# Edge-biased sixteen-head attention of all rows over twenty key rows

A Trainium2 kernel in raw Bass, and a series of changes to it. Each change is traced through the code, then its result is given.

The kernel first folds the weights and the twenty key rows of each batch into `g_hi`, `g_lo`, `rep` and `vblk`, and splits the self weight into `ws_hi` and `ws_lo`. It then walks `G` groups of four 128-row tiles; each engine runs a peeled first turn, a `Fori` over the middle groups and a last turn. For tile `t` the tensor engine computes the logits of tile `t + 1`, transposes the weights of `t`, computes the self rows of `t + 1` and adds the values of `t`, while the scalar engine splits inputs, takes exponentials and copies PSUM, the vector engine does the edge bias, softmax and output, and Pool forms `xl`. The sync engine loads `x`, `xT` and `adj` and stores `outb`. Hand-written semaphores that only count up order everything, each wait target being linear in the group index.

## The inputs

The reference program's inputs, by name, type and shape:

~~~text
x: float32 [2, 2048, 512]
cond_1024: float32 [2, 512]
mask_BxSxSx11_ik0: int32 [2, 2048, 2048, 11]
L0_cond_W_self: float32 [512, 1024]
L0_cond_b_self: float32 [512]
L0_cond_w_bias: float32 [11]
L0_cond_b_bias: float32 []
L0_cond_Wq: float32 [2, 512, 512]
L0_cond_bq: float32 [2, 512]
L0_cond_Wk: float32 [2, 512, 512]
L0_cond_bk: float32 [2, 512]
L0_cond_Wout: float32 [2, 16, 32, 512]
L0_cond_bout: float32 [2, 512]
~~~

## The kernel

This version passes the check below.

~~~python
from contextlib import ExitStack
import concourse.bass as bass
from concourse import mybir
F32 = mybir.dt.float32
F32R = mybir.dt.float32r
I32 = mybir.dt.int32
ALU = mybir.AluOpType
ACT = mybir.ActivationFunctionType
AX_X = mybir.AxisListType.X
P = 128
B = 2
F = 512
H = 16
DH = F // H
NG = 20
ND = 2
L = 11
DM = ND * NG
HM = H * DM
HALF = HM // 2
KC = F // P
TPG = 4
HPG = 3
NB = (H + HPG - 1) // HPG
BK = HPG * DM
BF = HPG * DH
Z_ROW = BK
VB_Z = 2 * DM
VB_K = VB_Z + 4
NEG = -9000000000000000.0
HUGE = 3.0e38
SCALE = float(DH) ** -0.5
C_BSELF = 0
C_BQ = C_BSELF + KC
C_BK = C_BQ + ND * KC
C_Q = C_BK + ND * KC
C_WB = C_Q + KC * B
C_BB = C_WB + L
NCOLS = C_BB + 1
def build(nc, x, xT, x20, adj, wselfT, w1, wqT, wkT, woT, cols, bout, out):
    G = x.shape[0]
    GPB = G // B
    N20 = B * NG
    with ExitStack() as ctx:
        def sb(name, shape, dt=F32):
            return ctx.enter_context(nc.sbuf_tensor(name, shape, dt))
        def sem(name):
            return ctx.enter_context(nc.semaphore(name))
        def sems(name, n):
            return [sem(f"{name}{j}") for j in range(n)]
        wself_sb = sb("wself_sb", [P, 2 * KC, F])
        w1_sb = sb("w1_sb", [P, KC, F])
        wq_sb = sb("wq_sb", [P, ND, KC, F])
        wkwo_sb = sb("wkwo_sb", [P, ND, KC, F])
        cols_sb = sb("cols_sb", [P, NCOLS])
        ident = sb("ident", [P, P])
        ones = sb("ones", [P, P])
        x20_sb = sb("x20_sb", [N20, F])
        vcq = sb("vcq", [P, 2 * KC, N20 + B])
        z20 = sb("z20", [P, N20])
        s20T = sb("s20T", [P, KC, N20 + B + 1])
        keyblk = sb("keyblk", [P, ND * KC, B, 4, NG])
        qc = sb("qc", [P, ND * KC, B + 1])
        ws_hi = sb("ws_hi", [P, KC, F], F32R)
        ws_lo = sb("ws_lo", [P, KC, F], F32R)
        g_hi = sb("g_hi", [P, B, KC, HM], F32R)
        g_lo = sb("g_lo", [P, B, KC, HM], F32R)
        rep = sb("rep", [P, B, HM], F32R)
        rep_f = sb("rep_f", [P, HM])
        vblk = sb("vblk", [P, B, F])
        bout_sb = sb("bout_sb", [B + 1, ND, F])
        m_sb = sb("m_sb", [P, ND * KC, F])
        gc_hi = wq_sb[0:B + 1, 0, :, :].rearrange("p a b -> p (a b)")[:, 0:B * HM]\
            .rearrange("p (b n) -> p b n", b=B)
        gc_lo = wq_sb[0:B + 1, 1, :, :].rearrange("p a b -> p (a b)")[:, 0:B * HM]\
            .rearrange("p (b n) -> p b n", b=B)
        v_sb = w1_sb[0:N20, 0:ND, :]
        crow = w1_sb[0:B + 1, ND, :]
        m_flat = m_sb[:, :, :].rearrange("p a b -> p (a b)")
        logit = m_flat[:, 0:HM]
        expd = m_flat[:, HM:2 * HM]
        wT = m_flat[:, 2 * HM:2 * HM + NB * P]
        outb = m_flat[:, 2 * HM + NB * P:2 * HM + NB * P + 2 * F].rearrange("p (s n) -> p s n", s=2)
        xT_sb = sb("xT_sb", [P, TPG, KC, P])
        xh = sb("xh", [P, TPG, KC, P], F32R)
        xl = sb("xl", [P, TPG, KC, P], F32R)
        x_sb = sb("x_sb", [P, TPG, F])
        rowsum = sb("rowsum", [P, TPG])
        rs_junk = sb("rs_junk", [P, F])
        adj_sb = sb("adj_sb", [P, TPG, L, DM], I32)
        vb = sb("vb", [P, TPG, DM])
        cond = sb("cond", [P, TPG, DM])
        negvb = sb("negvb", [P, TPG, DM])
        cap_next = sb("cap_next", [P, TPG, DM])
        cap = sb("cap", [P, TPG, DM])
        vbn = sb("vbn", [P, TPG, P])
        vbT = sb("vbT", [P, 2, P], F32R)
        mx = sb("mx", [P, H * ND])
        den = sb("den", [P, H * ND])
        rden = sb("rden", [P, H * ND])
        w = sb("w", [P, NB, P])
        def ps(name, shape):
            return ctx.enter_context(nc.psum_tensor(name, shape, F32))
        lgP = ps("lgP", [P, 2, 512])
        outP = [ps("outP0", [P, 512]), ps("outP1", [P, 512])]
        trP = ps("trP", [P, 2, 512])
        auxP = [ps("auxP0", [P, 512]), ps("auxP1", [P, 512])]
        foldP = [lgP[:, 0, :], lgP[:, 1, :], outP[0][:, :], outP[1][:, :]]
        x20_in, cols_in, w1_in, bout_in = sem("x20_in"), sem("cols_in"), sem("w1_in"), sem("bout_in")
        wself_in = sems("wself_in", 2)
        wq_in, wk_in, wo_in = sems("wq_in", ND), sem("wk_in"), sem("wo_in")
        consts_ready, keyblk_zeroed, bout_zeroed = sem("consts_ready"), sem("keyblk_zeroed"), sem("bout_zeroed")
        vbn_set, w_set, vblk_zeroed = sem("vbn_set"), sem("w_set"), sem("vblk_zeroed")
        x20T_done, vcqx_ready, sum20_done, z20_ready, vcq_ready = (
            sem("x20T_done"), sem("vcqx_ready"), sem("sum20_done"), sem("z20_ready"), sem("vcq_ready"))
        s20_done, s20_ready = sem("s20_done"), sem("s20_ready")
        m_done, m_ready = sem("m_done"), sem("m_ready")
        k_done, key_ready, qc_done, qc_ready = sem("k_done"), sem("key_ready"), sem("qc_done"), sem("qc_ready")
        fold_done, fold_hi, fold_lo = sem("fold_done"), sem("fold_hi"), sem("fold_lo")
        v_done, v_ready, crow_done, crow_ready = sem("v_done"), sem("v_ready"), sem("crow_done"), sem("crow_ready")
        vblk_in, rep_in, rep_ready, rep_step = sem("vblk_in"), sem("rep_in"), sem("rep_ready"), sem("rep_step")
        ws_hi_ready, ws_lo_ready = sem("ws_hi_ready"), sem("ws_lo_ready")
        vb01_done, vb01_ready, vbT_ready = sem("vb01_done"), sem("vb01_ready"), sem("vbT_ready")
        xT_in, x_in = sems("xT_in", TPG), sems("x_in", TPG)
        adj_in, adj_used = sem("adj_in"), sem("adj_used")
        xh_ready, xl_ready, rowsum_ready, z_ready = sem("xh_ready"), sem("xl_ready"), sem("rowsum_ready"), sem("z_ready")
        vb_step, vb_ready, cap_ready = sem("vb_step"), sem("vb_ready"), sem("cap_ready")
        lg_done, self_done = sem("lg_done"), sems("self_done", TPG)
        masked, max_ready, shifted, exp_ready = sem("masked"), sem("max_ready"), sem("shifted"), sem("exp_ready")
        den_ready, rden_ready, w_ready = sem("den_ready"), sem("rden_ready"), sem("w_ready")
        tr_done, tr_copied = sem("tr_done"), sem("tr_copied")
        pv_done, fin_ready, stored = sem("pv_done"), sem("fin_ready"), sems("stored", 2)
        W_STEPS = 3
        TR_COPIES = 2
        VB_STEPS = L + 4
        def slot_of(i, k):
            return i + k // TPG, k % TPG
        def free(eng, s, n):
            if not (isinstance(n, int) and n <= 0):
                eng.wait_ge(s, n)
        block = ctx.enter_context(nc.Block())
        @block.sync
        def _(sp):
            sp.dma_start(x20_sb[:, :], x20).then_inc(x20_in, 16)
            sp.dma_start(cols_sb[:, :], cols).then_inc(cols_in, 16)
            for half in range(2):
                sp.dma_start(wself_sb[:, half * KC:(half + 1) * KC, :],
                             wselfT[half * F:(half + 1) * F, :].rearrange("(c p) n -> p c n", p=P))\
                    .then_inc(wself_in[half], 16)
            sp.dma_start(w1_sb[:, :, :], w1.rearrange("(c p) n -> p c n", p=P)).then_inc(w1_in, 16)
            for d in range(ND):
                sp.dma_start(wq_sb[:, d, :, :], wqT[d].rearrange("(c p) n -> p c n", p=P)).then_inc(wq_in[d], 16)
            for d in range(ND):
                sp.dma_start(wkwo_sb[:, d, :, :], wkT[d].rearrange("(c p) n -> p c n", p=P)).then_inc(wk_in, 16)
            sp.dma_start(adj_sb[:, :, :, :], adj[0]).then_inc(adj_in, 16)
            for k in range(2):
                sp.dma_start(xT_sb[:, k, :, :], xT[0, k]).then_inc(xT_in[k], 16)
                sp.dma_start(x_sb[:, k, :], x[0, k]).then_inc(x_in[k], 16)
            sp.wait_ge(bout_zeroed, 1)
            sp.dma_start(bout_sb[B:B + 1, :, :], bout).then_inc(bout_in, 16)
            sp.wait_ge(k_done, 1)
            for d in range(ND):
                sp.dma_start(wkwo_sb[:, d, :, :], woT[d].rearrange("(c p) n -> p c n", p=P)).then_inc(wo_in, 16)
            for k in range(2, TPG):
                sp.dma_start(xT_sb[:, k, :, :], xT[0, k]).then_inc(xT_in[k], 16)
                sp.dma_start(x_sb[:, k, :], x[0, k]).then_inc(x_in[k], 16)
            sp.wait_ge(fold_hi, KC * (KC + 1))
            sp.wait_ge(fold_lo, KC * (KC + 1))
            sp.wait_ge(rep_ready, 2)
            for b in range(B):
                for r, src in enumerate((gc_hi[b:b + 1, b, :], gc_lo[b:b + 1, b, :],
                                         gc_hi[B:B + 1, b, :], gc_lo[B:B + 1, b, :])):
                    sp.dma_start(rep[VB_Z + r:VB_Z + r + 1, b, :].bitcast(F32), src).then_inc(rep_in, 16)
            sp.wait_ge(v_ready, ND)
            sp.wait_ge(vblk_zeroed, 1)
            for b in range(B):
                for d in range(ND):
                    for j in range(HPG):
                        r = slice(j * DM + d * NG, j * DM + (d + 1) * NG)
                        sp.dma_start(vblk[r, b, :].rearrange("p (h n) -> p h n", n=DH)[:, j::HPG, :],
                                     v_sb[b * NG:(b + 1) * NG, d, :].rearrange("p (h n) -> p h n", n=DH)[:, j::HPG, :])\
                            .then_inc(vblk_in, 16)
            sp.wait_ge(crow_ready, 2)
            for b in range(B):
                sp.dma_start(vblk[Z_ROW:Z_ROW + 1, b, :], crow[b:b + 1, :]).then_inc(vblk_in, 16)
                sp.dma_start(vblk[Z_ROW + 1:Z_ROW + 2, b, :], crow[B:B + 1, :]).then_inc(vblk_in, 16)
            def turn(i, last):
                if not last:
                    sp.wait_ge(adj_used, i + 1)
                    sp.dma_start(adj_sb[:, :, :, :], adj[i + 1]).then_inc(adj_in, 16)
                for k in range(TPG):
                    if not last:
                        sp.wait_ge(xl_ready, TPG * i + k + 1)
                        sp.dma_start(xT_sb[:, k, :, :], xT[i + 1, k]).then_inc(xT_in[k], 16)
                    sp.wait_ge(fin_ready, TPG * i + k + 1)
                    sp.dma_start(out[i, k], outb[:, k % 2, :]).then_inc(stored[k % 2], 16)
                    if not last:
                        sp.dma_start(x_sb[:, k, :], x[i + 1, k]).then_inc(x_in[k], 16)
            turn(0, False)
            with sp.Fori(1, G - 1) as i:
                turn(i, False)
            turn(G - 1, True)
            for s in range(2):
                sp.wait_ge(stored[s], 16 * G * TPG // 2)
        @block.tensor
        def _(pe):
            def mm(o, a, b, start, stop):
                return nc.tensor.matmul(o, a, b, start=start, stop=stop, skip_group_check=True)
            pe.wait_ge(x20_in, 16)
            pe.wait_ge(consts_ready, 3)
            for c in range(KC):
                last = nc.tensor.transpose(auxP[0][:, c * N20:(c + 1) * N20], x20_sb[:, c * P:(c + 1) * P],
                                           ident[0:N20, 0:N20])
            last.then_inc(x20T_done, 1)
            pe.wait_ge(vcqx_ready, 2)
            for c in range(KC):
                last = mm(auxP[1][:, 0:N20], ones[:, :], vcq[:, c, 0:N20], c == 0, c == KC - 1)
            last.then_inc(sum20_done, 1)
            pe.wait_ge(vcq_ready, 2)
            pe.wait_ge(wself_in[0], 16)
            pe.wait_ge(wself_in[1], 16)
            for f in range(KC):
                for c in range(2 * KC):
                    last = mm(trP[:, 0, f * 64:f * 64 + N20 + B], wself_sb[:, c, f * P:(f + 1) * P],
                              vcq[:, c, :], c == 0, c == 2 * KC - 1)
            last.then_inc(s20_done, 1)
            pe.wait_ge(w1_in, 16)
            for d in range(ND):
                pe.wait_ge(wq_in[d], 16)
                for c in range(KC):
                    n = d * KC + c
                    if n >= 4:
                        pe.wait_ge(m_ready, n - 3)
                    for f in range(KC):
                        last = mm(foldP[n % 4], wq_sb[:, d, f, c * P:(c + 1) * P], w1_sb[:, f, :], f == 0, f == KC - 1)
                    last.then_inc(m_done, 1)
            pe.wait_ge(s20_ready, 3)
            pe.wait_ge(wk_in, 16 * ND)
            for d in range(ND):
                for c in range(KC):
                    n = d * KC + c
                    for f in range(KC):
                        last = mm(trP[:, 1, n * N20:(n + 1) * N20], wkwo_sb[:, d, f, c * P:(c + 1) * P],
                                  s20T[:, f, 0:N20], f == 0, f == KC - 1)
            last.then_inc(k_done, 1)
            for d in range(ND):
                for c in range(KC):
                    n = d * KC + c
                    for f in range(KC):
                        last = mm(auxP[0][:, n * 4:n * 4 + B + 1], wq_sb[:, d, f, c * P:(c + 1) * P],
                                  s20T[:, f, N20:N20 + B + 1], f == 0, f == KC - 1)
            last.then_inc(qc_done, 1)
            for f in range(KC):
                last = nc.tensor.transpose(auxP[1][0:B + 1, f * P:(f + 1) * P], s20T[:, f, N20:N20 + B + 1], ident[:, :])
            last.then_inc(crow_done, 1)
            pe.wait_ge(m_ready, ND * KC)
            pe.wait_ge(key_ready, 4)
            pe.wait_ge(qc_ready, 2)
            n = 0
            for c in range(KC):
                for ic in range(KC + 1):
                    if n >= 4:
                        pe.wait_ge(fold_hi, n - 3)
                        pe.wait_ge(fold_lo, n - 3)
                    for d in range(ND):
                        if ic < KC:
                            o, a = foldP[n % 4], m_sb[:, d * KC + c, ic * P:(ic + 1) * P]
                        else:
                            o, a = foldP[n % 4][0:B + 1], qc[:, d * KC + c, :]
                        o = o[:, 0:B * 4 * DM].rearrange("p (b h n) -> p b h n", b=B, h=4)[:, :, :, d * NG:(d + 1) * NG]
                        last = mm(o, a, keyblk[:, d * KC + c, :, :, :], d == 0, d == 1)
                    last.then_inc(fold_done, 1)
                    n += 1
            pe.wait_ge(wo_in, 16 * ND)
            pe.wait_ge(crow_ready, 2)
            for d in range(ND):
                for f in range(KC):
                    last = mm(auxP[d][0:N20, :], s20T[:, f, 0:N20], wkwo_sb[:, d, f, :], f == 0, f == KC - 1)
                last.then_inc(v_done, 1)
            pe.wait_ge(vb_ready, 1)
            pe.wait_ge(z_ready, 2)
            for k in range(2):
                last = nc.tensor.transpose(trP[:, 1, k * P:(k + 1) * P], vbn[:, k, :], ident[:, :])
            last.then_inc(vb01_done, 1)
            def logits(i, k, b, first=False):
                t = TPG * i + k
                pe.wait_ge(xh_ready, t + 1)
                pe.wait_ge(xl_ready, t + 1)
                free(pe, masked, t)
                if not first:
                    free(pe, vbT_ready, t - 1)
                s = k % TPG
                for c in range(KC):
                    for a, g in ((xh, g_hi), (xh, g_lo), (xl, g_hi)):
                        for h in range(2):
                            mm(lgP[:, h, 0:HALF], a[:, s, c, :], g[:, b, c, h * HALF:(h + 1) * HALF],
                               c == 0 and a is xh and g is g_hi, False)
                for h in range(2):
                    last = mm(lgP[:, h, 0:HALF], vbT[0:VB_K, k % 2, :], rep[0:VB_K, b, h * HALF:(h + 1) * HALF],
                              False, True)
                last.then_inc(lg_done, 1)
            def self_rows(i, k, first=False):
                t = TPG * i + k
                if not first:
                    free(pe, fin_ready, t - 1)
                s = k % TPG
                for c in range(KC):
                    for a, g in ((xh, ws_hi), (xh, ws_lo), (xl, ws_hi)):
                        last = mm(outP[k % 2][:, :], a[:, s, c, :], g[:, c, :],
                                  c == 0 and a is xh and g is ws_hi, False)
                last.then_inc(self_done[s], 1)
            def turned(i, k, ahead, end):
                t = TPG * i + k
                pe.wait_ge(w_ready, W_STEPS * t + W_STEPS)
                free(pe, tr_copied, TR_COPIES * t)
                if not end:
                    free(pe, vbT_ready, t)
                for e in range(NB):
                    last = nc.tensor.transpose(trP[:, e // 4, (e % 4) * P:(e % 4 + 1) * P], w[:, e, :], ident[:, :])
                if ahead:
                    i2, s2 = slot_of(i, k + 2)
                    pe.wait_ge(vb_ready, i2 + 1)
                    pe.wait_ge(z_ready, t + 3)
                    last = nc.tensor.transpose(trP[:, 1, 2 * P:3 * P], vbn[:, s2, :], ident[:, :])
                last.then_inc(tr_done, 1)
            def values(i, k, b):
                t = TPG * i + k
                pe.wait_ge(tr_copied, TR_COPIES * t + TR_COPIES)
                for e in range(NB):
                    n = min(BF, F - e * BF)
                    last = mm(outP[k % 2][:, e * BF:e * BF + n], wT[:, e * P:(e + 1) * P],
                              vblk[:, b, e * BF:e * BF + n], False, e == NB - 1)
                last.then_inc(pv_done, 1)
            pe.wait_ge(ws_hi_ready, 1)
            pe.wait_ge(ws_lo_ready, 1)
            pe.wait_ge(fold_hi, KC * (KC + 1))
            pe.wait_ge(fold_lo, KC * (KC + 1))
            pe.wait_ge(rep_in, 16 * 4 * B)
            pe.wait_ge(vb01_ready, 1)
            logits(0, 0, 0, first=True)
            self_rows(0, 0, first=True)
            pe.wait_ge(vblk_in, 16 * (B * ND * HPG + 2 * B))
            def turn(i, last):
                b = i // GPB
                for k in range(TPG):
                    more = not (last and k == TPG - 1)
                    if more:
                        i1, _ = slot_of(i, k + 1)
                        logits_next = (i, k + 1) if k + 1 < TPG else (i + 1, 0)
                        logits(*logits_next, logits_next[0] // GPB)
                    turned(i, k, not (last and k >= TPG - 2), last and k == TPG - 1)
                    if more:
                        self_rows(*logits_next)
                    values(i, k, b)
            turn(0, False)
            with pe.Fori(1, G - 1) as i:
                turn(i, False)
            turn(G - 1, True)
        @block.scalar
        def _(act):
            def split_hi(i, k):
                i2, s = slot_of(i, k)
                act.wait_ge(xT_in[s], 16 * i2 + 16)
                free(act, self_done[s], i2)
                nc.scalar.activation(xh[:, s, :, :], xT_sb[:, s, :, :], ACT.Copy).then_inc(xh_ready, 1)
                act.wait_ge(x_in[s], 16 * i2 + 16)
                free(act, rowsum_ready, TPG * i + k)
                nc.scalar.activation(rs_junk[:, :], x_sb[:, s, :], ACT.Copy,
                                     accum_out=rowsum[:, s:s + 1]).then_inc(rowsum_ready, 1)
            act.wait_ge(wself_in[0], 16)
            nc.scalar.activation(ws_hi[:, :, :], wself_sb[:, 0:KC, :], ACT.Copy).then_inc(ws_hi_ready, 1)
            for n in range(ND * KC):
                act.wait_ge(m_done, n + 1)
                nc.scalar.activation(m_sb[:, n, :], foldP[n % 4], ACT.Copy).then_inc(m_ready, 1)
            split_hi(0, 0)
            split_hi(0, 1)
            n = 0
            for c in range(KC):
                for ic in range(KC + 1):
                    act.wait_ge(fold_done, n + 1)
                    if ic < KC:
                        o, a = g_hi[:, :, ic, :], foldP[n % 4]
                    else:
                        o, a = gc_hi, foldP[n % 4][0:B + 1]
                    nc.scalar.activation(o[:, :, c * 4 * DM:(c + 1) * 4 * DM].bitcast(F32R),
                                         a[:, 0:B * 4 * DM].rearrange("p (b n) -> p b n", b=B),
                                         ACT.Copy, scale=SCALE).then_inc(fold_hi, 1)
                    n += 1
            for d in range(ND):
                act.wait_ge(v_done, d + 1)
                nc.scalar.activation(v_sb[:, d, :], auxP[d][0:N20, :], ACT.Copy).then_inc(v_ready, 1)
            act.wait_ge(vb01_done, 1)
            nc.scalar.activation(vbT[:, :, :], trP[:, 1, 0:2 * P].rearrange("p (s n) -> p s n", s=2), ACT.Copy)\
                .then_inc(vb01_ready, 1)
            def turn(i, last):
                for k in range(TPG):
                    t = TPG * i + k
                    ahead = not (last and k >= TPG - 2)
                    if ahead:
                        split_hi(i, k + 2)
                    act.wait_ge(shifted, t + 1)
                    free(act, w_ready, W_STEPS * t)
                    nc.scalar.activation(expd, logit, ACT.Exp).then_inc(exp_ready, 1)
                    act.wait_ge(tr_done, t + 1)
                    free(act, pv_done, t)
                    nc.scalar.activation(wT[:, 0:4 * P], trP[:, 0, :], ACT.Copy).then_inc(tr_copied, 1)
                    nc.scalar.activation(wT[:, 4 * P:NB * P], trP[:, 1, 0:2 * P], ACT.Copy).then_inc(tr_copied, 1)
                    if ahead:
                        act.wait_ge(lg_done, t + 1)
                        nc.scalar.activation(vbT[:, k % 2, :], trP[:, 1, 2 * P:3 * P], ACT.Copy)\
                            .then_inc(vbT_ready, 1)
            turn(0, False)
            with act.Fori(1, G - 1) as i:
                turn(i, False)
            turn(G - 1, True)
        @block.vector
        def _(dve):
            nc.vector.memset(vcq[:, 0:KC, N20:N20 + B], 0.0).then_inc(vcqx_ready, 1)
            nc.vector.memset(keyblk[:, :, :, :, :], 0.0).then_inc(keyblk_zeroed, 1)
            dve.wait_ge(x20T_done, 1)
            nc.vector.tensor_copy(vcq[:, 0:KC, 0:N20], auxP[0][:, 0:KC * N20].rearrange("p (c n) -> p c n", c=KC))\
                .then_inc(vcqx_ready, 1)
            dve.wait_ge(sum20_done, 1)
            nc.vector.tensor_scalar(z20[:, :], auxP[1][:, 0:N20], 0.0, None, ALU.not_equal).then_inc(z20_ready, 1)
            dve.wait_ge(cols_in, 16)
            q_cols = cols_sb[:, C_Q:C_Q + KC * B].rearrange("p (c b) -> p c b", b=B)
            dve.wait_ge(z20_ready, 1)
            nc.vector.tensor_tensor(
                vcq[:, KC:2 * KC, 0:N20].rearrange("p c (b m) -> p c b m", b=B),
                z20[:, :].rearrange("p (b m) -> p b m", b=B).unsqueeze(1).to_broadcast([P, KC, B, NG]),
                q_cols.unsqueeze(3).to_broadcast([P, KC, B, NG]), ALU.mult).then_inc(vcq_ready, 1)
            nc.vector.tensor_copy(vcq[:, KC:2 * KC, N20:N20 + B], q_cols).then_inc(vcq_ready, 1)
            dve.wait_ge(ws_hi_ready, 1)
            nc.vector.tensor_tensor(ws_lo[:, :, :], wself_sb[:, 0:KC, :], ws_hi[:, :, :].bitcast(F32), ALU.subtract)\
                .then_inc(ws_lo_ready, 1)
            b_self = cols_sb[:, C_BSELF:C_BSELF + KC]
            dve.wait_ge(s20_done, 1)
            s20P = trP[:, 0, 0:KC * 64].rearrange("p (c n) -> p c n", c=KC)
            nc.vector.tensor_tensor(s20T[:, :, 0:N20], s20P[:, :, 0:N20],
                                    b_self.unsqueeze(2).to_broadcast([P, KC, N20]), ALU.add).then_inc(s20_ready, 1)
            nc.vector.tensor_copy(s20T[:, :, N20:N20 + B], s20P[:, :, N20:N20 + B]).then_inc(s20_ready, 1)
            nc.vector.tensor_copy(s20T[:, :, N20 + B:N20 + B + 1], b_self.unsqueeze(2)).then_inc(s20_ready, 1)
            adj_l = [adj_sb[:, :, j, :] for j in range(L)]
            w_bias = [cols_sb[:, C_WB + j:C_WB + j + 1] for j in range(L)]
            def link(ins, i, step):
                ins.then_inc(vb_step, 1)
                dve.wait_ge(vb_step, VB_STEPS * i + step)
            def edge_bias(i, part):
                if part == 0:
                    dve.wait_ge(adj_in, 16 * i + 16)
                    link(nc.vector.tensor_scalar(vb[:, :, :], adj_l[0], w_bias[0], cols_sb[:, C_BB:C_BB + 1],
                                                 ALU.mult, ALU.add), i, 1)
                for j in (range(1, 6) if part == 0 else range(6, L)):
                    link(nc.vector.scalar_tensor_tensor(vb[:, :, :], adj_l[j], w_bias[j], vb[:, :, :],
                                                        ALU.mult, ALU.add), i, j + 1)
            def edge_rows(i):
                link(nc.vector.tensor_copy(vbn[:, :, 0:DM].bitcast(F32R), vb[:, :, :]), i, L + 1)
                nc.vector.tensor_tensor(vbn[:, :, DM:2 * DM].bitcast(F32R), vb[:, :, :], vbn[:, :, 0:DM],
                                        ALU.subtract).then_inc(vb_ready, 1)
            def edge_cap(i):
                ins = nc.vector.tensor_reduce(cond[:, :, :], adj_sb[:, :, :, :].rearrange("p t l m -> p t m l"),
                                              AX_X, ALU.add)
                link(ins, i, L + 2)
                link(nc.vector.tensor_scalar(cap_next[:, :, :], cond[:, :, :], 0.0, HUGE, ALU.is_gt, ALU.mult), i, L + 3)
                nc.vector.tensor_scalar(negvb[:, :, :], vb[:, :, :], NEG, None, ALU.add).then_inc(adj_used, 1)
            def edge_cap_in(i):
                dve.wait_ge(adj_used, i + 1)
                link(nc.vector.tensor_tensor(negvb[:, :, :], negvb[:, :, :], cap_next[:, :, :], ALU.add), i, L + 4)
                nc.vector.tensor_copy(cap[:, :, :], negvb[:, :, :]).then_inc(cap_ready, 1)
            def row_flags(i, k):
                i2, s = slot_of(i, k)
                dve.wait_ge(rowsum_ready, TPG * i + k + 1)
                nc.vector.tensor_scalar(vbn[:, s, VB_Z:VB_Z + 2], rowsum[:, s:s + 1].to_broadcast([P, 2]),
                                        0.0, None, ALU.not_equal).then_inc(z_ready, 1)
            def shift(i, k):
                t = TPG * i + k
                dve.wait_ge(lg_done, t + 1)
                dve.wait_ge(cap_ready, i + 1)
                nc.vector.tensor_tensor(
                    logit.rearrange("p (a h n) -> p a h n", a=2, n=DM),
                    lgP[:, :, 0:HALF].rearrange("p a (h n) -> p a h n", n=DM),
                    cap[:, k, :].unsqueeze(1).unsqueeze(1).to_broadcast([P, 2, H // 2, DM]),
                    ALU.min).then_inc(masked, 1)
                dve.wait_ge(masked, t + 1)
                soft = logit.rearrange("p (g m) -> p g m", m=NG)
                nc.vector.tensor_reduce(mx[:, :], soft, AX_X, ALU.max).then_inc(max_ready, 1)
                dve.wait_ge(max_ready, t + 1)
                nc.vector.tensor_tensor(soft, soft, mx[:, :].unsqueeze(2).to_broadcast([P, H * ND, NG]),
                                        ALU.subtract).then_inc(shifted, 1)
            def weigh(i, k):
                t = TPG * i + k
                dve.wait_ge(exp_ready, t + 1)
                nc.vector.tensor_reduce(den[:, :], expd.rearrange("p (g m) -> p g m", m=NG), AX_X, ALU.add)\
                    .then_inc(den_ready, 1)
                dve.wait_ge(den_ready, t + 1)
                nc.vector.reciprocal(rden[:, :], den[:, :]).then_inc(rden_ready, 1)
                dve.wait_ge(rden_ready, t + 1)
                free(dve, tr_done, t)
                full = (NB - 1) * BK
                nf = full // NG
                nc.vector.tensor_tensor(
                    w[:, 0:NB - 1, 0:BK].rearrange("p e (g m) -> p e g m", m=NG),
                    expd[:, 0:full].rearrange("p (e g m) -> p e g m", e=NB - 1, m=NG),
                    rden[:, 0:nf].rearrange("p (e g) -> p e g", e=NB - 1).unsqueeze(3)
                    .to_broadcast([P, NB - 1, BK // NG, NG]), ALU.mult).then_inc(w_ready, 1)
                nc.vector.tensor_tensor(
                    w[:, NB - 1, 0:HM - full].rearrange("p (g m) -> p g m", m=NG),
                    expd[:, full:HM].rearrange("p (g m) -> p g m", m=NG),
                    rden[:, nf:].unsqueeze(2).to_broadcast([P, H * ND - nf, NG]), ALU.mult).then_inc(w_ready, 1)
                nc.vector.tensor_scalar(w[:, :, Z_ROW:Z_ROW + 1], rowsum[:, k:k + 1].unsqueeze(1)
                                        .to_broadcast([P, NB, 1]), 0.0, None, ALU.not_equal).then_inc(w_ready, 1)
            def finish(i, k):
                t = TPG * i + k
                dve.wait_ge(pv_done, t + 1)
                dve.wait_ge(x_in[k], 16 * i + 16)
                free(dve, stored[k % 2], 16 * (2 * i + k // 2))
                nc.vector.scalar_tensor_tensor(outb[:, k % 2, :], outP[k % 2][:, :], 0.0, x_sb[:, k, :],
                                               ALU.max, ALU.add).then_inc(fin_ready, 1)
            edge_bias(0, 0)
            edge_bias(0, 1)
            dve.wait_ge(vbn_set, 2)
            edge_rows(0)
            edge_cap(0)
            edge_cap_in(0)
            b_k = cols_sb[:, C_BK:C_BK + ND * KC]
            kP = trP[:, 1, 0:ND * KC * N20].rearrange("p (c b m) -> p c b m", b=B, m=NG)
            dve.wait_ge(k_done, 1)
            dve.wait_ge(keyblk_zeroed, 1)
            for h in range(4):
                r = slice(h * DH, (h + 1) * DH)
                nc.vector.tensor_tensor(keyblk[r, :, :, h, :], kP[r],
                                        b_k[r].unsqueeze(2).unsqueeze(2).to_broadcast([DH, ND * KC, B, NG]),
                                        ALU.add).then_inc(key_ready, 1)
            dve.wait_ge(qc_done, 1)
            qcP = auxP[0][:, 0:ND * KC * 4].rearrange("p (c n) -> p c n", n=4)
            nc.vector.tensor_copy(qc[:, :, 0:B], qcP[:, :, 0:B]).then_inc(qc_ready, 1)
            nc.vector.tensor_tensor(qc[:, :, B:B + 1], qcP[:, :, B:B + 1],
                                    cols_sb[:, C_BQ:C_BQ + ND * KC].unsqueeze(2), ALU.add).then_inc(qc_ready, 1)
            dve.wait_ge(crow_done, 1)
            dve.wait_ge(bout_in, 16)
            nc.vector.tensor_tensor(crow, auxP[1][0:B + 1, :], bout_sb[:, 0, :], ALU.add).then_inc(crow_ready, 1)
            dve.wait_ge(crow_ready, 1)
            nc.vector.tensor_tensor(crow, crow, bout_sb[:, 1, :], ALU.add).then_inc(crow_ready, 1)
            row_flags(0, 0)
            row_flags(0, 1)
            n = 0
            for c in range(KC):
                for ic in range(KC + 1):
                    dve.wait_ge(fold_hi, n + 1)
                    if ic < KC:
                        o, hi, a = g_lo[:, :, ic, :], g_hi[:, :, ic, :], foldP[n % 4]
                    else:
                        o, hi, a = gc_lo, gc_hi, foldP[n % 4][0:B + 1]
                    s = slice(c * 4 * DM, (c + 1) * 4 * DM)
                    nc.vector.scalar_tensor_tensor(o[:, :, s].bitcast(F32R),
                                                   a[:, 0:B * 4 * DM].rearrange("p (b n) -> p b n", b=B),
                                                   SCALE, hi[:, :, s].bitcast(F32), ALU.mult, ALU.subtract)\
                        .then_inc(fold_lo, 1)
                    n += 1
            shift(0, 0)
            dve.wait_ge(w_set, 2)
            weigh(0, 0)
            def turn(i, last):
                for k in range(TPG):
                    more = not (last and k == TPG - 1)
                    if k == TPG - 1 and not last:
                        edge_cap_in(i + 1)
                    if more:
                        shift(*((i, k + 1) if k + 1 < TPG else (i + 1, 0)))
                    if not (last and k >= TPG - 2):
                        row_flags(i, k + 2)
                    finish(i, k)
                    if not last and k == 1:
                        edge_bias(i + 1, 1)
                        edge_rows(i + 1)
                    if more:
                        weigh(*((i, k + 1) if k + 1 < TPG else (i + 1, 0)))
                    if not last and k == 0:
                        edge_bias(i + 1, 0)
                    if not last and k == 2:
                        edge_cap(i + 1)
            turn(0, False)
            with dve.Fori(1, G - 1) as i:
                turn(i, False)
            turn(G - 1, True)
        @block.gpsimd
        def _(pool):
            nc.gpsimd.memset(ident[:, :], 0.0).then_inc(consts_ready, 1)
            nc.gpsimd.memset(ones[:, :], 1.0).then_inc(consts_ready, 1)
            pool.wait_ge(consts_ready, 1)
            nc.gpsimd.affine_select(out=ident[:, :], in_=ident[:, :], compare_op=ALU.not_equal, fill=1.0, base=0,
                                    pattern=[[-1, P]], channel_multiplier=1).then_inc(consts_ready, 1)
            nc.gpsimd.memset(bout_sb[:, :, :], 0.0).then_inc(bout_zeroed, 1)
            nc.gpsimd.memset(vbn[:, :, VB_Z:VB_K], 1.0).then_inc(vbn_set, 1)
            nc.gpsimd.memset(vbn[:, :, VB_K:P], 0.0).then_inc(vbn_set, 1)
            nc.gpsimd.memset(rep_f[:, :], 0.0).then_inc(rep_step, 1)
            for part in range(2):
                pool.wait_ge(rep_step, part + 1)
                nc.gpsimd.affine_select(out=rep_f[:, :], in_=rep_f[:, :], compare_op=ALU.not_equal, fill=1.0,
                                        base=-part * DM, pattern=[[0, H], [-1, DM]], channel_multiplier=1)\
                    .then_inc(rep_step, 1)
            pool.wait_ge(rep_step, 3)
            for b in range(B):
                nc.gpsimd.tensor_copy(rep[:, b, :], rep_f[:, :]).then_inc(rep_ready, 1)
            nc.gpsimd.memset(vblk[:, :, :], 0.0).then_inc(vblk_zeroed, 1)
            nc.gpsimd.memset(w[:, :, :], 0.0).then_inc(w_set, 1)
            pool.wait_ge(w_set, 1)
            nc.gpsimd.memset(w[:, :, Z_ROW + 1:Z_ROW + 2], 1.0).then_inc(w_set, 1)
            def split_lo(i, k):
                i2, s = slot_of(i, k)
                pool.wait_ge(xh_ready, TPG * i + k + 1)
                free(pool, self_done[s], i2)
                nc.gpsimd.tensor_tensor(xl[:, s, :, :], xT_sb[:, s, :, :], xh[:, s, :, :].bitcast(F32),
                                        ALU.subtract).then_inc(xl_ready, 1)
            split_lo(0, 0)
            split_lo(0, 1)
            def turn(i, last):
                for k in range(TPG):
                    if not (last and k >= TPG - 2):
                        split_lo(i, k + 2)
            turn(0, False)
            with pool.Fori(1, G - 1) as i:
                turn(i, False)
            turn(G - 1, True)
        return nc
def kernel(**inputs):
    import numpy as np
    import concourse.bacc as bacc
    from concourse.bass_utils import run_bass_kernel_spmd
    def arr(name):
        return np.asarray(inputs[name])
    x = arr("x")
    adj = arr("mask_BxSxSx11_ik0")
    pre = "L0_cond_"
    n = x.shape[1]
    groups = B * n // (P * TPG)
    x_t = x.reshape(groups, TPG, P, F)
    xT = x_t.reshape(groups, TPG, P, KC, P).transpose(0, 1, 4, 3, 2)
    a0 = adj[:, :, :NG, :].transpose(0, 1, 3, 2)
    a1 = adj[:, :NG, :, :].transpose(0, 2, 3, 1)
    a = np.concatenate([a0, a1], axis=3).reshape(groups, TPG, P, L, DM).transpose(0, 2, 1, 3, 4)
    def columns(v):
        return v.reshape(-1, P).T
    cols = np.concatenate([
        columns(arr(pre + "b_self")), columns(arr(pre + "bq")), columns(arr(pre + "bk")),
        arr("cond_1024").reshape(B, KC, P).transpose(2, 1, 0).reshape(P, KC * B),
        np.broadcast_to(arr(pre + "w_bias"), (P, L)), np.broadcast_to(arr(pre + "b_bias"), (P, 1))], axis=1)
    w_self = arr(pre + "W_self")
    arrays = {
        "x": x_t, "xT": xT, "x20": x[:, :NG].reshape(B * NG, F), "adj": a,
        "wselfT": w_self.T, "w1": w_self[:, :F],
        "wqT": arr(pre + "Wq").transpose(0, 2, 1), "wkT": arr(pre + "Wk").transpose(0, 2, 1),
        "woT": arr(pre + "Wout").reshape(ND, F, F).transpose(0, 2, 1),
        "cols": cols, "bout": arr(pre + "bout").reshape(1, ND, F),
    }
    arrays = {k: np.ascontiguousarray(v) for k, v in arrays.items()}
    nc = bacc.Bacc("TRN2", target_bir_lowering=False, num_devices=1)
    aps = {k: nc.dram_tensor(f"in_{k}", v.shape, mybir.dt.from_np(v.dtype), kind="ExternalInput").ap()
           for k, v in arrays.items()}
    out = nc.dram_tensor("out", x_t.shape, F32, kind="ExternalOutput").ap()
    build(nc, *(aps[k] for k in arrays), out)
    r = run_bass_kernel_spmd(nc, [{f"in_{k}": v for k, v in arrays.items()}], core_ids=[0])
    return r.results[0]["out"].reshape(B, n, F)
~~~

## The check

Each version is built for the chip and then run in the instruction-level simulator with its race detector on. The run must end, and the outputs must be finite and agree with the reference within bounds. A version can fail by a data race (a PSUM bank conflict among them), a semaphore race, a deadlock, NaN or inf, wrong values, a read of memory that it has not written, or a refusal by the build. The simulator fills memory that was never written with NaN and refuses most reads of bytes that still belong to an earlier tile.

## Change 1, to the kernel above

~~~diff
--- before.py
+++ after.py
@@ -196,8 +196,7 @@
                     sp.dma_start(out[i, k], outb[:, k % 2, :]).then_inc(stored[k % 2], 16)
                     if not last:
                         sp.dma_start(x_sb[:, k, :], x[i + 1, k]).then_inc(x_in[k], 16)
-            turn(0, False)
-            with sp.Fori(1, G - 1) as i:
+            with sp.Fori(0, G - 1) as i:
                 turn(i, False)
             turn(G - 1, True)
             for s in range(2):
@@ -286,9 +285,9 @@
                 t = TPG * i + k
                 pe.wait_ge(xh_ready, t + 1)
                 pe.wait_ge(xl_ready, t + 1)
-                free(pe, masked, t)
+                pe.wait_ge(masked, t)
                 if not first:
-                    free(pe, vbT_ready, t - 1)
+                    pe.wait_ge(vbT_ready, t - 1)
                 s = k % TPG
                 for c in range(KC):
                     for a, g in ((xh, g_hi), (xh, g_lo), (xl, g_hi)):
~~~

The sync engine's peeled first turn is folded into `Fori(0, G - 1)`, and `logits` on the tensor engine waits on `masked` and `vbT_ready` directly instead of through `free`. Two things are to be checked: whether every wait in `logits` has a non-negative target that is already met for the first tiles, and whether the sync loop at `i` = 0 issues the same DMAs behind the same semaphore values as the peeled turn.

`logits(0, 0, 0, first=True)` has `t` = 0, so `pe.wait_ge(masked, t)` asks for 0, the value a semaphore starts with, and `first` skips `vbT_ready`. The next call, in `turn(0, False)`, is for tile 1 and asks for `masked` 1 and `vbT_ready` 0. `shift(0, 0)` supplies the 1. The scalar engine copies the `vbT` slot of tile `t + 2` at step `t`, so tile 2 asks for `vbT_ready` 1, which is its own copy. No target is negative, and none names a later event.

The sync engine's `turn` calls no `free`. At `i` = 0 its targets are `adj_used` 1 and `xl_ready` and `fin_ready` 1 to 4. It loads `adj[1]`, `xT[1, k]` and `x[1, k]` and stores `out[0, k]`, the same numbers as with the integer 0.

The loop covers 0 to `G - 2`, and `turn(G - 1, True)` takes the last group. Each `stored[s]` therefore receives two stores per group, 32 · `G` in all, which equals `16 * G * TPG // 2`.

Verdict: it passes the check.

Result: the version passed the check.

## Change 2, on top of change 1

~~~diff
--- before.py
+++ after.py
@@ -360,10 +360,10 @@
             def split_hi(i, k):
                 i2, s = slot_of(i, k)
                 act.wait_ge(xT_in[s], 16 * i2 + 16)
-                free(act, self_done[s], i2)
+                act.wait_ge(self_done[s], i2)
                 nc.scalar.activation(xh[:, s, :, :], xT_sb[:, s, :, :], ACT.Copy).then_inc(xh_ready, 1)
                 act.wait_ge(x_in[s], 16 * i2 + 16)
-                free(act, rowsum_ready, TPG * i + k)
+                act.wait_ge(rowsum_ready, TPG * i + k)
                 nc.scalar.activation(rs_junk[:, :], x_sb[:, s, :], ACT.Copy,
                                      accum_out=rowsum[:, s:s + 1]).then_inc(rowsum_ready, 1)
             act.wait_ge(wself_in[0], 16)
@@ -398,18 +398,17 @@
                     if ahead:
                         split_hi(i, k + 2)
                     act.wait_ge(shifted, t + 1)
-                    free(act, w_ready, W_STEPS * t)
+                    act.wait_ge(w_ready, W_STEPS * t)
                     nc.scalar.activation(expd, logit, ACT.Exp).then_inc(exp_ready, 1)
                     act.wait_ge(tr_done, t + 1)
-                    free(act, pv_done, t)
+                    act.wait_ge(pv_done, t)
                     nc.scalar.activation(wT[:, 0:4 * P], trP[:, 0, :], ACT.Copy).then_inc(tr_copied, 1)
                     nc.scalar.activation(wT[:, 4 * P:NB * P], trP[:, 1, 0:2 * P], ACT.Copy).then_inc(tr_copied, 1)
                     if ahead:
                         act.wait_ge(lg_done, t + 1)
                         nc.scalar.activation(vbT[:, k % 2, :], trP[:, 1, 2 * P:3 * P], ACT.Copy)\
                             .then_inc(vbT_ready, 1)
-            turn(0, False)
-            with act.Fori(1, G - 1) as i:
+            with act.Fori(0, G - 1) as i:
                 turn(i, False)
             turn(G - 1, True)
         @block.vector
~~~

The scalar engine's peeled first turn is folded into `Fori(0, G - 1)`, and its `free` calls become plain `wait_ge` calls. Two things are to be checked: whether the targets for `w_ready`, `pv_done`, `self_done` and `rowsum_ready` are zero, and so met at once, wherever `free` emitted no wait, and whether the loop at `i` = 0 computes the same slots and semaphore counts as the peeled turn.

`free` left out a wait only for an integer target of 0 or less. In the prologue `split_hi(0, 0)` has `self_done[0]` 0 and `rowsum_ready` 0, and `split_hi(0, 1)` has `self_done[1]` 0 and `rowsum_ready` 1. In turn 0, `slot_of(0, 2)` and `slot_of(0, 3)` give `i2` = 0, so `self_done` is again 0. `W_STEPS * t` and the `pv_done` target `t` are 0 for tile 0 alone. Each left-out target was exactly 0, never negative, and a wait for 0 is met at once.

In the loop, `s = k % TPG` and `k % 2` come from the Python `k`, so the buffers do not depend on `i`; only wait targets do. At `i` = 0 steps 2 and 3 reach `slot_of` values (1, 0) and (1, 1), with `self_done` 1 and `rowsum_ready` 4 and 5.

That trip adds 4 to `exp_ready`, 8 to `tr_copied` and 4 to `vbT_ready`. Over prologue, loop and last turn, `split_hi` runs 2 + 4 · (`G` - 1) + 2 = 4 · `G` times, once per tile.

Verdict: it passes the check.

Result: the version passed the check.

## Change 3, on top of change 1

~~~diff
--- before.py
+++ after.py
@@ -301,7 +301,7 @@
             def self_rows(i, k, first=False):
                 t = TPG * i + k
                 if not first:
-                    free(pe, fin_ready, t - 1)
+                    pe.wait_ge(fin_ready, t - 1)
                 s = k % TPG
                 for c in range(KC):
                     for a, g in ((xh, ws_hi), (xh, ws_lo), (xl, ws_hi)):
@@ -360,10 +360,10 @@
             def split_hi(i, k):
                 i2, s = slot_of(i, k)
                 act.wait_ge(xT_in[s], 16 * i2 + 16)
-                free(act, self_done[s], i2)
+                act.wait_ge(self_done[s], i2)
                 nc.scalar.activation(xh[:, s, :, :], xT_sb[:, s, :, :], ACT.Copy).then_inc(xh_ready, 1)
                 act.wait_ge(x_in[s], 16 * i2 + 16)
-                free(act, rowsum_ready, TPG * i + k)
+                act.wait_ge(rowsum_ready, TPG * i + k)
                 nc.scalar.activation(rs_junk[:, :], x_sb[:, s, :], ACT.Copy,
                                      accum_out=rowsum[:, s:s + 1]).then_inc(rowsum_ready, 1)
             act.wait_ge(wself_in[0], 16)
@@ -608,7 +608,7 @@
             def split_lo(i, k):
                 i2, s = slot_of(i, k)
                 pool.wait_ge(xh_ready, TPG * i + k + 1)
-                free(pool, self_done[s], i2)
+                pool.wait_ge(self_done[s], i2)
                 nc.gpsimd.tensor_tensor(xl[:, s, :, :], xT_sb[:, s, :, :], xh[:, s, :, :].bitcast(F32),
                                         ALU.subtract).then_inc(xl_ready, 1)
             split_lo(0, 0)
@@ -617,8 +617,7 @@
                 for k in range(TPG):
                     if not (last and k >= TPG - 2):
                         split_lo(i, k + 2)
-            turn(0, False)
-            with pool.Fori(1, G - 1) as i:
+            with pool.Fori(0, G - 1) as i:
                 turn(i, False)
             turn(G - 1, True)
         return nc
~~~

The Pool engine's peeled first turn is folded into its loop, and `self_rows`, `split_hi` and `split_lo` wait directly instead of through `free`. Two things are to be checked: whether the `fin_ready` target `t - 1` in `self_rows` is never negative and never asks for a `finish` that depends on it, and whether `self_done[s]` reaching `i2` still guards each reuse of `xh` and `xl` from `i` = 0.

`self_rows(0, 0, first=True)` skips the wait, and the next call is for tile 1, where `t - 1` is 0. For tile `t` the target `t - 1` is the increment by `finish` of tile `t - 2`, the last reader of `outP[t % 2]`. That `finish` waits for `pv_done` `t - 1`, from `values` of tile `t - 2`. The target is never negative, and the tensor engine issues those `values` one step before `self_rows` of tile `t`, so the circle does not close.

`self_rows` increments `self_done[s]` once per group. In turn 0, `split_lo` for steps 0 and 1 has `i2` = 0 and fills slots 2 and 3 for the first time. Steps 2 and 3 have `slot_of` (1, 0) and (1, 1) and ask for 1, which means group 0's `self_rows` on that slot is done.

Its `logits` was issued before it, and the page "TensorE: Matmul & The Clock Gate" of the Trainium skill states that matmuls complete in program order. `self_done[s]` reaching `i2` therefore covers every matmul read of `xh` and `xl` and, through the `xl_ready` wait in `logits`, Pool's read of `xh`. `split_hi` uses the same targets.

Verdict: it passes the check.

Result: the version passed the check.

## Change 4, to the kernel above

~~~diff
--- before.py
+++ after.py
@@ -312,9 +312,9 @@
             def turned(i, k, ahead, end):
                 t = TPG * i + k
                 pe.wait_ge(w_ready, W_STEPS * t + W_STEPS)
-                free(pe, tr_copied, TR_COPIES * t)
+                pe.wait_ge(tr_copied, TR_COPIES * t)
                 if not end:
-                    free(pe, vbT_ready, t)
+                    pe.wait_ge(vbT_ready, t)
                 for e in range(NB):
                     last = nc.tensor.transpose(trP[:, e // 4, (e % 4) * P:(e % 4 + 1) * P], w[:, e, :], ident[:, :])
                 if ahead:
@@ -352,8 +352,7 @@
                     if more:
                         self_rows(*logits_next)
                     values(i, k, b)
-            turn(0, False)
-            with pe.Fori(1, G - 1) as i:
+            with pe.Fori(0, G - 1) as i:
                 turn(i, False)
             turn(G - 1, True)
         @block.scalar
~~~

The tensor engine's peeled first turn is folded into `Fori(0, G - 1)`, and `turned` waits on `tr_copied` and `vbT_ready` directly. Two things are to be checked: whether every wait with a runtime target, including `t - 1` in `logits` and `self_rows`, is non-negative and satisfiable at `i` = 0, and whether `i // GPB` and `logits_next[0] // GPB` select the right batch of `g_hi`, `rep` and `vblk` on every iteration.

At `i` = 0 and `k` = 0 the loop calls `logits` for tile 1, with `masked` 1 and `vbT_ready` 0. `turned` for tile 0 asks for `w_ready` 3, `tr_copied` 0 and `vbT_ready` 0, and `self_rows` for tile 1 asks for `fin_ready` 0. `weigh(0, 0)` in the vector prologue supplies `w_ready` 3. At `k` = 1, `turned` asks for `tr_copied` 2 and `vbT_ready` 1. The scalar engine's step for tile 0 gives both after `tr_done` 1 and `lg_done` 1, which are already issued. These targets are non-negative and come from earlier steps, and the `z_ready` 3 of `turned` for tile 0 comes from `row_flags(0, 2)`, which stands behind `lg_done` 2, already issued.

`b = i // GPB` is 0 at `i` = 0 and picks `vblk[:, 0, ...]` for tiles of group 0. For `k` below 3, `logits_next[0]` is `i`. For `k` = 3 it is `i + 1`, the group whose tile is being prepared, so `g_hi` and `rep` follow the next tile.

The loop runs `i` from 0 to `G - 2`. The largest `i + 1` is `G - 1`, and with `GPB = G // B` its quotient is 1, the last batch. The last turn passes the integer `G - 1`.

Verdict: it passes the check.

Result: the version passed the check.

## Change 5, on top of change 2

~~~diff
--- before.py
+++ after.py
@@ -135,9 +135,6 @@
         VB_STEPS = L + 4
         def slot_of(i, k):
             return i + k // TPG, k % TPG
-        def free(eng, s, n):
-            if not (isinstance(n, int) and n <= 0):
-                eng.wait_ge(s, n)
         block = ctx.enter_context(nc.Block())
         @block.sync
         def _(sp):
@@ -301,7 +298,7 @@
             def self_rows(i, k, first=False):
                 t = TPG * i + k
                 if not first:
-                    free(pe, fin_ready, t - 1)
+                    pe.wait_ge(fin_ready, t - 1)
                 s = k % TPG
                 for c in range(KC):
                     for a, g in ((xh, ws_hi), (xh, ws_lo), (xl, ws_hi)):
@@ -311,9 +308,9 @@
             def turned(i, k, ahead, end):
                 t = TPG * i + k
                 pe.wait_ge(w_ready, W_STEPS * t + W_STEPS)
-                free(pe, tr_copied, TR_COPIES * t)
+                pe.wait_ge(tr_copied, TR_COPIES * t)
                 if not end:
-                    free(pe, vbT_ready, t)
+                    pe.wait_ge(vbT_ready, t)
                 for e in range(NB):
                     last = nc.tensor.transpose(trP[:, e // 4, (e % 4) * P:(e % 4 + 1) * P], w[:, e, :], ident[:, :])
                 if ahead:
@@ -351,8 +348,7 @@
                     if more:
                         self_rows(*logits_next)
                     values(i, k, b)
-            turn(0, False)
-            with pe.Fori(1, G - 1) as i:
+            with pe.Fori(0, G - 1) as i:
                 turn(i, False)
             turn(G - 1, True)
         @block.scalar
@@ -493,7 +489,7 @@
                 dve.wait_ge(den_ready, t + 1)
                 nc.vector.reciprocal(rden[:, :], den[:, :]).then_inc(rden_ready, 1)
                 dve.wait_ge(rden_ready, t + 1)
-                free(dve, tr_done, t)
+                dve.wait_ge(tr_done, t)
                 full = (NB - 1) * BK
                 nf = full // NG
                 nc.vector.tensor_tensor(
@@ -511,7 +507,7 @@
                 t = TPG * i + k
                 dve.wait_ge(pv_done, t + 1)
                 dve.wait_ge(x_in[k], 16 * i + 16)
-                free(dve, stored[k % 2], 16 * (2 * i + k // 2))
+                dve.wait_ge(stored[k % 2], 16 * (2 * i + k // 2))
                 nc.vector.scalar_tensor_tensor(outb[:, k % 2, :], outP[k % 2][:, :], 0.0, x_sb[:, k, :],
                                                ALU.max, ALU.add).then_inc(fin_ready, 1)
             edge_bias(0, 0)
@@ -577,8 +573,7 @@
                         edge_bias(i + 1, 0)
                     if not last and k == 2:
                         edge_cap(i + 1)
-            turn(0, False)
-            with dve.Fori(1, G - 1) as i:
+            with dve.Fori(0, G - 1) as i:
                 turn(i, False)
             turn(G - 1, True)
         @block.gpsimd
@@ -607,7 +602,7 @@
             def split_lo(i, k):
                 i2, s = slot_of(i, k)
                 pool.wait_ge(xh_ready, TPG * i + k + 1)
-                free(pool, self_done[s], i2)
+                pool.wait_ge(self_done[s], i2)
                 nc.gpsimd.tensor_tensor(xl[:, s, :, :], xT_sb[:, s, :, :], xh[:, s, :, :].bitcast(F32),
                                         ALU.subtract).then_inc(xl_ready, 1)
             split_lo(0, 0)
@@ -616,8 +611,7 @@
                 for k in range(TPG):
                     if not (last and k >= TPG - 2):
                         split_lo(i, k + 2)
-            turn(0, False)
-            with pool.Fori(1, G - 1) as i:
+            with pool.Fori(0, G - 1) as i:
                 turn(i, False)
             turn(G - 1, True)
         return nc
~~~

The helper `free` is removed, its remaining calls become plain waits, and the tensor, vector and Pool engines run their first turn inside `Fori(0, G - 1)`. Two things are to be checked: whether each former `free` target, such as `t - 1` for `fin_ready`, is non-negative and reachable for the first tiles, and whether the vector loop's `vb_step`, `stored` and `adj_in` counts at `i` = 0 equal those of the peeled turn.

The first `self_rows` skips its wait and the second, for tile 1, asks for `fin_ready` 0. For tile 0 the targets of `tr_copied`, `vbT_ready` and `tr_done` are 0, and `self_done[s]` asks for `i2` = 0 until slot 0 is used again. For tile 1, `turned` asks for `tr_copied` 2 and `vbT_ready` 1, both from the scalar engine's step for tile 0, and `weigh` asks for `tr_done` 1, from `turned(0, 0)`. That needs `w_ready` 3 and `vb_ready` 1 from the prologue and `z_ready` 3 from `row_flags(0, 2)`. Each target is non-negative and comes from an earlier event.

Per group the links number 6 and 5 in `edge_bias`, 1 in `edge_rows`, 2 in `edge_cap` and 1 in `edge_cap_in`: 15, equal to `VB_STEPS`. The prologue leaves 15, and the trip `i` = 0 handles group 1 with targets 16 to 30.

`adj_in` asks for 32, the prologue load plus the sync engine's load of `adj[1]`. `stored[k % 2]` asks for 0, 0, 16, 16, one store of that slot for `k` 2 and 3. These are the integer turn's values.

Verdict: it passes the check.

Result: the version passed the check.

## Change 6, to the kernel above

~~~diff
--- before.py
+++ after.py
@@ -566,10 +566,12 @@
                     if k == TPG - 1 and not last:
                         edge_cap_in(i + 1)
                     if more:
-                        shift(*((i, k + 1) if k + 1 < TPG else (i + 1, 0)))
+                        i1, k1 = (i, k + 1) if k + 1 < TPG else (i + 1, 0)
+                        shift(i1, k1)
                     if not (last and k >= TPG - 2):
                         row_flags(i, k + 2)
-                    finish(i, k)
+                    if not last and k == 0:
+                        edge_bias(i + 1, 0)
                     if not last and k == 1:
                         edge_bias(i + 1, 1)
                         edge_rows(i + 1)
~~~

In the vector engine's `turn`, the `finish(i, k)` call is replaced by an `edge_bias(i + 1, 0)` call at `k == 0`, and the arguments of `shift` are named first. Two things are to be checked: whether `fin_ready` still gets the one increment per tile that `self_rows` and the sync engine await, and whether the `link` calls in a turn still advance `vb_step` by the `VB_STEPS` that `link` assumes.

`fin_ready` is incremented only inside `finish`, and the diff removes its only call. The sync engine then waits for 1, and `self_rows` for tile 2 waits for `t - 1` = 1; neither can pass. That stall comes late. `adj[1]` is loaded before the sync wait, and the tensor engine still completes `turned(0, 0)`, so `weigh(0, 1)` gets `exp_ready` 2 and `tr_done` 1 and the vector engine runs on.

The line `edge_bias(i + 1, 0)` after `weigh` at `k == 0` is untouched by the diff, so turn 0 calls `edge_bias(1, 0)` twice. The prologue leaves `vb_step` at 15. The first call's six links wait for 16 to 21 and leave 21.

The second call's `tensor_scalar` rewrites `vb`, and its `link` waits for 15 + 1 = 16, already passed. The `scalar_tensor_tensor` for `j` = 1 then reads `vb` with nothing holding it behind that write. The page "VectorE: DVE Perf Modes" of the Trainium skill says the drain between vector instructions does not make such a read safe. The data race on `vb` is met before the stall.

Verdict: it fails with a data race.

Result: the version failed with a data race.

~~~text
RaceCondition: Single-core race (core 0)
READ(vb) without proper synchronization with prior op WRITE(vb) which is DVE instruction #82, but this READ is only synchronized with DVE instructions through #78.
Prior Instruction I-1884 : DVE TensorScalarPtr wait:S[adj_in]>=32 out=[dt.float32@vb_set:[[160, 128], [1, 160]]] in=[dt.int32@adj_sb_set:[[1760, 128], [440, 4], [1, 40]], dt.float32@cols_sb_set+28:[[40, 128], [1, 1]], dt.float32@cols_sb_set+39:[[40, 128], [1, 1]]] op0=AluOpType.mult reverse0=False op1=AluOpType.add reverse1=False apply_transpose=False is_tensor_scalar_addr=False is_scalar_tensor_tensor=False is_tensor_tensor_scan=False negate_second_output=False  update:S[vb_step]++1
[cut]
~~~

## Change 7, on top of change 3

~~~diff
--- before.py
+++ after.py
@@ -135,9 +135,6 @@
         VB_STEPS = L + 4
         def slot_of(i, k):
             return i + k // TPG, k % TPG
-        def free(eng, s, n):
-            if not (isinstance(n, int) and n <= 0):
-                eng.wait_ge(s, n)
         block = ctx.enter_context(nc.Block())
         @block.sync
         def _(sp):
@@ -311,9 +308,9 @@
             def turned(i, k, ahead, end):
                 t = TPG * i + k
                 pe.wait_ge(w_ready, W_STEPS * t + W_STEPS)
-                free(pe, tr_copied, TR_COPIES * t)
+                pe.wait_ge(tr_copied, TR_COPIES * t)
                 if not end:
-                    free(pe, vbT_ready, t)
+                    pe.wait_ge(vbT_ready, t)
                 for e in range(NB):
                     last = nc.tensor.transpose(trP[:, e // 4, (e % 4) * P:(e % 4 + 1) * P], w[:, e, :], ident[:, :])
                 if ahead:
@@ -351,8 +348,7 @@
                     if more:
                         self_rows(*logits_next)
                     values(i, k, b)
-            turn(0, False)
-            with pe.Fori(1, G - 1) as i:
+            with pe.Fori(0, G - 1) as i:
                 turn(i, False)
             turn(G - 1, True)
         @block.scalar
@@ -363,7 +359,6 @@
                 act.wait_ge(self_done[s], i2)
                 nc.scalar.activation(xh[:, s, :, :], xT_sb[:, s, :, :], ACT.Copy).then_inc(xh_ready, 1)
                 act.wait_ge(x_in[s], 16 * i2 + 16)
-                act.wait_ge(rowsum_ready, TPG * i + k)
                 nc.scalar.activation(rs_junk[:, :], x_sb[:, s, :], ACT.Copy,
                                      accum_out=rowsum[:, s:s + 1]).then_inc(rowsum_ready, 1)
             act.wait_ge(wself_in[0], 16)
@@ -398,18 +393,17 @@
                     if ahead:
                         split_hi(i, k + 2)
                     act.wait_ge(shifted, t + 1)
-                    free(act, w_ready, W_STEPS * t)
+                    act.wait_ge(w_ready, W_STEPS * t)
                     nc.scalar.activation(expd, logit, ACT.Exp).then_inc(exp_ready, 1)
                     act.wait_ge(tr_done, t + 1)
-                    free(act, pv_done, t)
+                    act.wait_ge(pv_done, t)
                     nc.scalar.activation(wT[:, 0:4 * P], trP[:, 0, :], ACT.Copy).then_inc(tr_copied, 1)
                     nc.scalar.activation(wT[:, 4 * P:NB * P], trP[:, 1, 0:2 * P], ACT.Copy).then_inc(tr_copied, 1)
                     if ahead:
                         act.wait_ge(lg_done, t + 1)
                         nc.scalar.activation(vbT[:, k % 2, :], trP[:, 1, 2 * P:3 * P], ACT.Copy)\
                             .then_inc(vbT_ready, 1)
-            turn(0, False)
-            with act.Fori(1, G - 1) as i:
+            with act.Fori(0, G - 1) as i:
                 turn(i, False)
             turn(G - 1, True)
         @block.vector
@@ -494,7 +488,7 @@
                 dve.wait_ge(den_ready, t + 1)
                 nc.vector.reciprocal(rden[:, :], den[:, :]).then_inc(rden_ready, 1)
                 dve.wait_ge(rden_ready, t + 1)
-                free(dve, tr_done, t)
+                dve.wait_ge(tr_done, t)
                 full = (NB - 1) * BK
                 nf = full // NG
                 nc.vector.tensor_tensor(
@@ -512,7 +506,7 @@
                 t = TPG * i + k
                 dve.wait_ge(pv_done, t + 1)
                 dve.wait_ge(x_in[k], 16 * i + 16)
-                free(dve, stored[k % 2], 16 * (2 * i + k // 2))
+                dve.wait_ge(stored[k % 2], 16 * (2 * i + k // 2))
                 nc.vector.scalar_tensor_tensor(outb[:, k % 2, :], outP[k % 2][:, :], 0.0, x_sb[:, k, :],
                                                ALU.max, ALU.add).then_inc(fin_ready, 1)
             edge_bias(0, 0)
@@ -578,8 +572,7 @@
                         edge_bias(i + 1, 0)
                     if not last and k == 2:
                         edge_cap(i + 1)
-            turn(0, False)
-            with dve.Fori(1, G - 1) as i:
+            with dve.Fori(0, G - 1) as i:
                 turn(i, False)
             turn(G - 1, True)
         @block.gpsimd
~~~

The helper `free` is removed, the tensor, scalar and vector loops start at 0, and `split_hi` no longer waits on `rowsum_ready`. Two things are to be checked: whether successive activations writing `rs_junk`, notably in `split_hi(0, 0)` and `split_hi(0, 1)`, are ordered by some remaining wait, and whether every wait that replaces `free` has a non-negative target reachable at `i` = 0.

`split_hi(0, 0)` and `split_hi(0, 1)` follow each other in the scalar engine's prologue, and each ends in an activation that writes all of `rs_junk`. Between the two activations the engine waits for `xT_in[1]` 16, `self_done[1]` 0 and `x_in[1]` 16. The two loads are issued in the sync prologue with no wait on the scalar engine. The latest scalar completion known there comes with `m_done` 8, whose matmuls waited for `m_ready` 4: the fourth copy into `m_sb`, before either write. `rowsum_ready` is incremented by the first write, but the scalar engine no longer waits on it.

The second write of `rs_junk` is therefore not ordered behind the first, a data race under the check. No line reads `rs_junk` and the sums go to separate columns of `rowsum`, so no value that a line reads depends on the order of the two writes.

The new direct waits ask for `2 * t`, `t` or `3 * t`, all 0 at tile 0, and `stored` asks for 0, 0, 16, 16. At tile 1 they need counts from the steps of tile 0, so that place holds.

Verdict: it fails with a data race.

Result: the version failed with a data race.

~~~text
RaceCondition: Single-core race (core 0)
WRITE(rs_junk) without proper synchronization with prior op WRITE(rs_junk) which is Activation instruction #11, but this WRITE is only synchronized with Activation instructions through #5.
Prior Instruction I-1211 : ACT Activation wait:S[x_in0]>=16 out=[dt.float32@rs_junk_set:[[512, 128], [1, 512]], dt.float32@rowsum_set:[[4, 128], [1, 1]]] in=[dt.float32@x_sb_set:[[2048, 128], [1, 512]], 0, 1, 0] func=ActivationFunctionType.Copy  update:S[rowsum_ready]++1
Current Instruction I-1216 : ACT Activation wait:S[x_in1]>=16 out=[dt.float32@rs_junk_set:[[512, 128], [1, 512]], dt.float32@rowsum_set+1:[[4, 128], [1, 1]]] in=[dt.float32@x_sb_set+512:[[2048, 128], [1, 512]], 0, 1, 0] func=ActivationFunctionType.Copy  update:S[rowsum_ready]++1
~~~

## Change 8, to the kernel above

~~~diff
--- before.py
+++ after.py
@@ -361,10 +361,9 @@
             def split_hi(i, k):
                 i2, s = slot_of(i, k)
                 act.wait_ge(xT_in[s], 16 * i2 + 16)
-                free(act, self_done[s], i2)
+                act.wait_ge(self_done[s], i2)
                 nc.scalar.activation(xh[:, s, :, :], xT_sb[:, s, :, :], ACT.Copy).then_inc(xh_ready, 1)
                 act.wait_ge(x_in[s], 16 * i2 + 16)
-                free(act, rowsum_ready, TPG * i + k)
                 nc.scalar.activation(rs_junk[:, :], x_sb[:, s, :], ACT.Copy,
                                      accum_out=rowsum[:, s:s + 1]).then_inc(rowsum_ready, 1)
             act.wait_ge(wself_in[0], 16)
~~~

In `split_hi`, the `self_done[s]` wait is issued directly, and the `rowsum_ready` wait before the row-sum activation is removed. Two things are to be checked: whether the writes of `rs_junk` by successive calls, notably `split_hi(0, 0)` and `split_hi(0, 1)`, are ordered by some remaining wait, and whether each slot of `rowsum` is rewritten only after `row_flags` and `weigh` have read its previous tile.

Each `split_hi` ends in `nc.scalar.activation(rs_junk[:, :], x_sb[:, s, :], ACT.Copy,`, over the whole of `rs_junk`. In the prologue `split_hi(0, 1)` follows `split_hi(0, 0)` directly. Its waits are `xT_in[1]` 16, `self_done[1]` 0 and `x_in[1]` 16. The first and last are DMA counts from loads that wait for no scalar instruction, and the middle one is met from the start. Issue order alone remains, and the page "ScalarE: Activation LUTs" of the Trainium skill measures back-to-back ACTIVATEs as overlapping. The two writes of `rs_junk` are unordered: a data race.

For `rowsum`, column `s` is rewritten only after `x_in[s]` reaches `16 * i2 + 16`. The sync engine issues that load after `fin_ready` of the slot's previous tile. That `finish` waits for `pv_done`, behind `tr_copied`, `tr_done` and `w_ready`, whose third increment is the read in `weigh`; `row_flags` lies earlier through `z_ready`. This place holds.

Nothing reads `rs_junk`, so no value that a line reads depends on the order of the two writes; the check's ordering rule is what breaks.

Verdict: it fails with a data race.

Result: the version failed with a data race.

~~~text
RaceCondition: Single-core race (core 0)
WRITE(rs_junk) without proper synchronization with prior op WRITE(rs_junk) which is Activation instruction #11, but this WRITE is only synchronized with Activation instructions through #5.
Prior Instruction I-1476 : ACT Activation wait:S[x_in0]>=16 out=[dt.float32@rs_junk_set:[[512, 128], [1, 512]], dt.float32@rowsum_set:[[4, 128], [1, 1]]] in=[dt.float32@x_sb_set:[[2048, 128], [1, 512]], 0, 1, 0] func=ActivationFunctionType.Copy  update:S[rowsum_ready]++1
Current Instruction I-1481 : ACT Activation wait:S[x_in1]>=16 out=[dt.float32@rs_junk_set:[[512, 128], [1, 512]], dt.float32@rowsum_set+1:[[4, 128], [1, 1]]] in=[dt.float32@x_sb_set+512:[[2048, 128], [1, 512]], 0, 1, 0] func=ActivationFunctionType.Copy  update:S[rowsum_ready]++1
~~~
